# Causal masking of the running-max scores moved from the tensor engine to the vector engine, with one head per job and re-derived ring banks

A Trainium2 kernel in raw Bass, reviewed for correctness before it was run.

## The reference

~~~python
import numpy as np
import jax
import jax.numpy as jnp
def _softmax(x, axis=-1):
    return jax.nn.softmax(x, axis=axis)
def _gelu(x):
    return jax.nn.gelu(x, approximate=True)
def _silu(x):
    return jax.nn.silu(x)
def _sigmoid(x):
    return jax.nn.sigmoid(x)
def _layernorm(x, axis=-1, eps=1e-05):
    m = jnp.mean(x, axis=axis, keepdims=True)
    v = jnp.var(x, axis=axis, keepdims=True)
    return (x - m) / jnp.sqrt(v + eps)
def _scatter_add(tgt, idx, src, axis=0):
    return tgt.at[idx].add(src)
def _segment_sum(src, seg, n):
    return jax.ops.segment_sum(src, seg, n)
kernel_name = 'mk_sandwich_d1_jaxref_r4_7fc7d1'
def setup_inputs(seed: int=0):
    np.random.seed(seed)
    _w = jnp.asarray
    def _L0_attn_setup():
        import jax, jax.numpy as jnp
        import numpy as np
        B, S, D = (2, 512, 256)
        H = 16
        HD = D // H
        SCALE = HD ** (-0.5)
        key = jax.random.key(seed)
        ks = jax.random.split(key, 9)
        init = lambda k, shape: jax.random.normal(k, shape, dtype=jnp.float32) * (1.0 / np.sqrt(shape[-1]))
        return {'x': jax.random.normal(ks[0], (B, S, D), dtype=jnp.float32), 'wq': init(ks[1], (D, D)), 'bq': jnp.zeros((D,), jnp.float32), 'wk': init(ks[2], (D, D)), 'bk': jnp.zeros((D,), jnp.float32), 'wv': init(ks[3], (D, D)), 'bv': jnp.zeros((D,), jnp.float32), 'wo': init(ks[4], (D, D)), 'bo': jnp.zeros((D,), jnp.float32)}
    _L0_attn_in = _L0_attn_setup()
    def _L0_ffn_setup():
        import jax, jax.numpy as jnp
        import numpy as np
        TOP_K = 2
        key = jax.random.key(seed)
        ks = jax.random.split(key, 6)
        B, S, D, E = (8, 1024, 256, 8)
        s = 1.0 / np.sqrt(D)
        return {'x': jax.random.normal(ks[0], (B, S, D), dtype=jnp.float32), 'Wr': jax.random.normal(ks[1], (D, E), dtype=jnp.float32) * s, 'br': jnp.zeros((E,), dtype=jnp.float32), 'W1': jax.random.normal(ks[2], (E, D, D), dtype=jnp.float32) * s, 'b1': jnp.zeros((E, D), dtype=jnp.float32), 'W2': jax.random.normal(ks[3], (E, D, D), dtype=jnp.float32) * s, 'b2': jnp.zeros((E, D), dtype=jnp.float32)}
    _L0_ffn_in = _L0_ffn_setup()
    _d = {'L0_attn_x': _L0_attn_in['x'], 'L0_attn_wq': _L0_attn_in['wq'], 'L0_attn_bq': _L0_attn_in['bq'], 'L0_attn_wk': _L0_attn_in['wk'], 'L0_attn_bk': _L0_attn_in['bk'], 'L0_attn_wv': _L0_attn_in['wv'], 'L0_attn_bv': _L0_attn_in['bv'], 'L0_attn_wo': _L0_attn_in['wo'], 'L0_attn_bo': _L0_attn_in['bo'], 'L0_ffn_Wr': _L0_ffn_in['Wr'], 'L0_ffn_br': _L0_ffn_in['br'], 'L0_ffn_W1': _L0_ffn_in['W1'], 'L0_ffn_b1': _L0_ffn_in['b1'], 'L0_ffn_W2': _L0_ffn_in['W2'], 'L0_ffn_b2': _L0_ffn_in['b2']}
    _x0 = _d['L0_attn_x']
    _d['L0_attn_x'] = jax.random.normal(jax.random.fold_in(jax.random.key(seed), 1), (4, 2048, 256), dtype=_x0.dtype)
    del _x0
    return _d
def reference(L0_attn_x, L0_attn_wq, L0_attn_bq, L0_attn_wk, L0_attn_bk, L0_attn_wv, L0_attn_bv, L0_attn_wo, L0_attn_bo, L0_ffn_Wr, L0_ffn_br, L0_ffn_W1, L0_ffn_b1, L0_ffn_W2, L0_ffn_b2):
    def _L0_attn_ref(x, wq, bq, wk, bk, wv, bv, wo, bo):
        import jax, jax.numpy as jnp
        import numpy as np
        B, S, D = (2, 512, 256)
        H = 16
        HD = D // H
        SCALE = HD ** (-0.5)
        b, s, d = x.shape
        q = (x @ wq + bq).reshape(b, s, H, HD).transpose(0, 2, 1, 3)
        k = (x @ wk + bk).reshape(b, s, H, HD).transpose(0, 2, 1, 3)
        v = (x @ wv + bv).reshape(b, s, H, HD).transpose(0, 2, 1, 3)
        scores = jnp.einsum('bhqd,bhkd->bhqk', q, k) * SCALE
        causal = jnp.tril(jnp.ones((s, s), dtype=bool))
        scores = jnp.where(causal, scores, -jnp.inf)
        weights = jax.nn.softmax(scores, axis=-1)
        out = jnp.einsum('bhqk,bhkd->bhqd', weights, v)
        out = out.transpose(0, 2, 1, 3).reshape(b, s, d)
        return out @ wo + bo
    def _L0_ffn_ref(x, Wr, br, W1, b1, W2, b2):
        import jax, jax.numpy as jnp
        import numpy as np
        TOP_K = 2
        k = TOP_K
        scores0 = x[:, 0, :] @ Wr + br
        _, idx = jax.lax.top_k(scores0, k)
        W1g, b1g = (W1[idx], b1[idx])
        W2g, b2g = (W2[idx], b2[idx])
        h = jnp.einsum('bsd,bkde->bkse', x, W1g) + b1g[:, :, None, :]
        h = jax.nn.gelu(h, approximate=False)
        o = jnp.einsum('bkse,bkef->bksf', h, W2g) + b2g[:, :, None, :]
        return jnp.sum(o, axis=1) / k
    x = L0_attn_x
    x = x + _layernorm(_L0_attn_ref(_layernorm(x, axis=-1), L0_attn_wq, L0_attn_bq, L0_attn_wk, L0_attn_bk, L0_attn_wv, L0_attn_bv, L0_attn_wo, L0_attn_bo), axis=-1)
    x = x + _layernorm(_L0_ffn_ref(_layernorm(x, axis=-1), L0_ffn_Wr, L0_ffn_br, L0_ffn_W1, L0_ffn_b1, L0_ffn_W2, L0_ffn_b2), axis=-1)
    return x
_drawn_inputs = setup_inputs
def setup_inputs(seed=0):
    import zlib
    import numpy as np
    out = dict(_drawn_inputs(seed))
    spreads = {'L0_attn_bq': (0.0, 0.1),
     'L0_attn_bk': (0.0, 0.1),
     'L0_attn_bv': (0.0, 0.1),
     'L0_attn_bo': (0.0, 0.1),
     'L0_ffn_br': (0.0, 0.1),
     'L0_ffn_b1': (0.0, 0.1),
     'L0_ffn_b2': (0.0, 0.1)}
    factors = {}
    for name, (base, spread) in spreads.items():
        noise = np.random.default_rng([zlib.crc32(name.encode()), seed]).standard_normal(out[name].shape)
        drawn = base * np.exp(spread * noise) if base else spread * noise
        out[name] = jnp.asarray(drawn.astype(out[name].dtype))
    for name, factor in factors.items():
        out[name] = (out[name] * factor).astype(out[name].dtype)
    return out
~~~

## The kernel before

This version passed the check below.

Parts that the change does not touch are left out, as marked.

~~~python
from contextlib import ExitStack
import concourse.bass as bass
from concourse import mybir
F32 = mybir.dt.float32
BF16 = mybir.dt.bfloat16
I32 = mybir.dt.int32
ALU = mybir.AluOpType
ACT = mybir.ActivationFunctionType
AX = mybir.AxisListType
P = 128
B, S, D = 4, 2048, 256
H, HD = 16, 16
E = 8
KD = D // P
CH = 512
TT = CH // P
NC = S // CH
NT = S // P
HG = 4
NG = H // HG
VW = 32
EPS = 1e-5
SCALE = float(HD) ** -0.5
NEG = -1e30
SETS = [[(0, 0), (0, 1), (1, 0), (1, 1)], [(0, 2), (2, 0)]]
HALF = P // 2
KA = HD * len(SETS[0])
KB = HD * len(SETS[1])
HP = HG // 2
class Chain:
    def __init__(self, eng, sem, base):
        self.eng, self.sem, self.base, self.n = eng, sem, base, 0
    def mark(self, ins):
        self.n += 1
        ins.then_inc(self.sem, 1)
    def wait(self):
        self.eng.wait_ge(self.sem, self.base + self.n)
LN_MARKS = 4
class LayerNorm:
# ... lines 40 to 47 left out
    def variance(self, chain, src, var_done):
# ... lines 49 to 60 left out
        chain.wait()
        v.tensor_tensor(self.var[:, :], tmp[:, 3, :], tmp[:, 1, :], ALU.add).then_inc(var_done, 1)
    def root(self, eps, std_done):
        self.nc.scalar.activation(self.std[:, :], self.var[:, :], ACT.Sqrt, bias=eps[:, 0:1],
                                  scale=1.0 / D).then_inc(std_done, 1)
    def normalise(self, chain, src, dst):
        v = self.nc.vector
        chain.mark(v.reciprocal(self.rstd[:, :], self.std[:, :]))
        chain.wait()
        for t in range(TT):
            last = v.tensor_scalar(dst[:, t], src[:, t], self.mean[:, t:t + 1], self.rstd[:, t:t + 1],
                                   ALU.subtract, ALU.mult)
        return last
class Constants:
    IDENT, EPS_SET, BUILT = 2, 3, 9 + E
    LOADS = 4
    def __init__(self, nc, ctx):
        def sb(name, shape, dt):
            return ctx.enter_context(nc.sbuf_tensor(name, shape, dt))
        self.nc = nc
        self.ident = sb("ident", [P, P], F32)
        self.query_of = sb("query_of", [P, P], BF16)
        self.later = sb("later", [P, P], BF16)
        self.eps = sb("eps", [P, 1], F32)
        self.place = sb("place", [1, E], F32)
        self.wo = sb("wo", [P, KD, D], F32)
        self.bo = sb("bo", [P, D], F32)
        self.wr = sb("wr", [P, KD, E], F32)
        self.br = sb("br", [1, E], F32)
        self.set = ctx.enter_context(nc.semaphore("const_set"))
        self.loaded = ctx.enter_context(nc.semaphore("const_loaded"))
    def build_first(self, pool):
        self.nc.gpsimd.memset(self.ident[:, :], 0.0).then_inc(self.set, 1)
        pool.wait_ge(self.set, 1)
        self.nc.gpsimd.affine_select(out=self.ident[:, :], in_=self.ident[:, :], compare_op=ALU.not_equal,
                                     fill=1.0, base=0, pattern=[[-1, P]], channel_multiplier=1
                                     ).then_inc(self.set, 1)
        self.nc.gpsimd.memset(self.eps[:, :], EPS).then_inc(self.set, 1)
    def build_rest(self, pool):
        self.nc.gpsimd.memset(self.query_of[:, :], 0.0).then_inc(self.set, 1)
        self.nc.gpsimd.memset(self.later[:, :], 0.0).then_inc(self.set, 1)
        pool.wait_ge(self.set, 5)
        at = 5
        for step, (to, op, first, fill) in enumerate(((self.query_of, ALU.not_equal, 0, 2.0 ** 70),
                                                      (self.query_of, ALU.not_equal, 1, 1.0))):
            for h in range(2):
                half = to[h * HALF:(h + 1) * HALF, :]
                ins = self.nc.gpsimd.affine_select(out=half, in_=half, compare_op=op, fill=fill, base=first,
                                                   pattern=[[-1, P]], channel_multiplier=2)
            ins.then_inc(self.set, 1)
            at += 1
            pool.wait_ge(self.set, at)
        for to_fill, op, fill in ((1, ALU.not_equal, -2.0 ** -30), (1, ALU.is_ge, -2.0 ** 40)):
            for h in range(2):
                half = self.later[h * HALF:(h + 1) * HALF, :]
                ins = self.nc.gpsimd.affine_select(out=half, in_=half, compare_op=op, fill=fill, base=to_fill,
                                                   pattern=[[-1, P]], channel_multiplier=2)
            ins.then_inc(self.set, 1)
            at += 1
            pool.wait_ge(self.set, at)
        for e in range(E):
            pool.wait_ge(self.set, at + e)
            self.nc.gpsimd.memset(self.place[:, e:e + 1], float(e - E)).then_inc(self.set, 1)
    def load(self, sp, ins):
        sp.dma_start(self.wo[:, :], ins["wo"].rearrange("(k p) n -> p k n", p=P)).then_inc(self.loaded, 16)
        sp.dma_start(self.wr[:, :], ins["wr"].rearrange("(k p) n -> p k n", p=P)).then_inc(self.loaded, 16)
        sp.dma_start(self.bo[:, :], ins["bo"].partition_broadcast(P)).then_inc(self.loaded, 16)
        sp.dma_start(self.br[:, :], ins["br"].unsqueeze(0)).then_inc(self.loaded, 16)
class Chunks:
    def __init__(self, nc, ctx, ins, o_scr, inv_scr):
        def sb(name, shape):
            return ctx.enter_context(nc.sbuf_tensor(name, shape, F32))
        def sem(name):
            return ctx.enter_context(nc.semaphore(name))
# ... lines 135 to 151 left out
    def load_sums(self, sp, q):
# ... lines 153 to 156 left out
        sp.dma_start(self.pair_sums[:, :], self.o_scr[bass.ds(q * 2 * HG, 2 * HG), HD:HD + 1, :]
                     .rearrange("h o (a n) -> h (o a) n", n=2 * HG * S // P)).then_inc(self.sums_ld, 16)
    def invert_sums(self, v, q):
        v.wait_ge(self.sums_ld, (q + 1) * 16)
        self.nc.vector.reciprocal(self.pair_sums[:, :], self.pair_sums[:, :]).then_inc(self.sums_inv, 1)
    def store_inverses(self, sp, q):
        sp.wait_ge(self.sums_inv, q + 1)
# ... lines 164 to 166 left out
    def load_ctx(self, eng, b, c, done):
        for k in range(KD):
            heads = bass.ds(b * H + k * 2 * HG, 2 * HG)
            eng.dma_start(self.cc[:, c, k], self.o_scr[heads, 0:HD, c * CH:(c + 1) * CH]).then_inc(done, 16)
            eng.dma_start(self.inv[:, c, k], self.inv_scr[heads, c * CH:(c + 1) * CH].unsqueeze(1)
                          .to_broadcast([2 * HG, HD, CH])).then_inc(done, 16)
    LOADS = 4
    def load_first(self, eng):
# ... lines 175 to 178 left out
class Groups:
    LOADS = 2 * 2 * sum(map(len, SETS)) + 2
    SET_ONES = 2
    def __init__(self, nc, ctx, qk_scr, v_scr):
        self.nc, self.qk_scr, self.v_scr = nc, qk_scr, v_scr
        self.qT = ctx.enter_context(nc.sbuf_tensor("g_qT", [P, 2, HP, 2, S], BF16))
        self.kT = ctx.enter_context(nc.sbuf_tensor("g_kT", [P, 2, HP, 2, S], BF16))
        self.vS = ctx.enter_context(nc.sbuf_tensor("g_v", [P, 2, NT, HG * VW], F32))
        self.loaded = [ctx.enter_context(nc.semaphore(f"g_loaded{p}")) for p in range(2)]
    def write_ones(self, done):
        for p in range(2):
            row = p * HALF + KB
            self.nc.gpsimd.memset(self.kT[row:row + 1, :, :, 1, :], 1.0).then_inc(done, 1)
    def load(self, sp, at, g):
        for part in range(self.LOADS):
            self.load_part(sp, at, g, part)
    def load_part(self, sp, at, g, part):
        per_side = 2 * sum(map(len, SETS))
        if part < 2 * per_side:
# ... lines 198 to 208 left out
def stage_a(nc, ins, qk_scr, v_scr, consts, groups, chunks):
    with ExitStack() as ctx:
        def sb(name, shape, dt):
            return ctx.enter_context(nc.sbuf_tensor(name, shape, dt))
        def pb(name, shape, dt):
            return ctx.enter_context(nc.psum_tensor(name, shape, dt))
        def sem(name):
            return ctx.enter_context(nc.semaphore(name))
# ... lines 217 to 250 left out
        STORES = 2 * KD + NG
# ... lines 252 to 259 left out
        def _(sp):
            sp.dma_start(x_sb[:, 0], x_t[0]).then_inc(x_ld[0], 16)
            for i, name in enumerate(("wq", "wk", "wv")):
                sp.dma_start(w[:, i], ins[name].rearrange("(k p) n -> p k n", p=P)).then_inc(w_ld, 16)
            with nc.allow_non_contiguous_dma(reason="512 words of bias"):
                for i, name in enumerate(("bq", "bk")):
                    sp.dma_start(bqk[:, i], ins[name].rearrange("(k p) -> p k", p=P)).then_inc(w_ld, 16)
            sp.dma_start(bvb[:, :], ins["bv"].partition_broadcast(P)).then_inc(w_ld, 16)
            sp.dma_start(x_sb[:, 1], x_t[1]).then_inc(x_ld[1], 16)
            def store_v(b, c):
                for g in range(NG):
                    sp.dma_start(v_scr[bass.ds(b * NG + g, 1), c * CH:(c + 1) * CH, :]
                                 .rearrange("a (t p) n -> p (a t) n", p=P),
                                 v_sb[:, c % 2, :, g * HG * VW:(g + 1) * HG * VW]).then_inc(stored[c % 2], 16)
            def body(b, last):
                for c in range(NC):
# ... lines 276 to 283 left out
                    for i, (lo, hi) in enumerate(portions(last, c)):
                        sp.wait_ge(chunk_done, n + 1 + 1 + i)
                        for at in range(lo, hi):
                            t, m = divmod(at, KD)
                            sp.dma_start(qk_scr[t, :, bass.ds(b * D + m * P, P), c * CH:(c + 1) * CH]
                                         .rearrange("s p n -> p s n"), parts[:, p, at]).then_inc(stored[p], 16)
                    if not (last and c == NC - 1):
                        store_v(b, c)
# ... lines 292 to 303 left out
        @block.gpsimd
        def _(pool):
            consts.build_first(pool)
            nc.gpsimd.memset(v_sb[:, :, :, :], 0.0).then_inc(v_set, 1)
            pool.wait_ge(v_set, 1)
            nc.gpsimd.memset(v_sb[:, :, :, :].rearrange("p b t (h e) -> p (b t h) e", e=VW)[:, :, HD:HD + 1],
                             1.0).then_inc(v_set, 1)
            pool.wait_ge(v_set, 2)
            groups.write_ones(v_set)
            pool.wait_ge(v_set, 2 + Groups.SET_ONES)
            consts.build_rest(pool)
        @block.vector
        def _(v):
# ... lines 317 to 361 left out
            v.wait_ge(w_ld, 6 * 16)
            nc.vector.tensor_scalar(bqs[:, :], bqk[:, 0], SCALE, None, ALU.mult).then_inc(b_scaled, 1)
            batches(v, body)
        @block.scalar
        def _(act):
# ... lines 367 to 372 left out
            def body(b, last):
                for c in range(NC):
# ... lines 375 to 377 left out
                    for i in range(2 * KD):
                        act.wait_ge(qk_done, n * 2 * KD + i + 1)
                        t, m = divmod(i, KD)
                        nc.scalar.activation(full[:, i], psQK[:, i], ACT.Identity,
                                             bias=bqs[:, m:m + 1] if t == 0 else bqk[:, 1, m:m + 1],
                                             scale=SCALE if t == 0 else 1.0).then_inc(full_s, 1)
                    if after:
                        copy_xT(*after)
# ... lines 386 to 393 left out
                    for i, (lo, hi) in enumerate(portions(last, c)):
                        act.wait_ge(rest_done, n + 1 + i)
                        nc.scalar.copy(parts[:, p, lo:hi, 1], rest[:, lo:hi]).then_inc(mid_done, 1)
            act.wait_ge(consts.set, consts.EPS_SET)
            for p in range(2):
                act.sem_inc(stored[p], 16)
# ... lines 400 to 405 left out
        def _(pe):
            def turn(b, c):
                pe.wait_ge(xn_done, b * NC + c + 1)
                for k in range(KD):
                    for t in range(TT):
                        ins_ = nc.tensor.transpose(psT[:, k, t * P:(t + 1) * P], xn[:, c % 2, t, k * P:(k + 1) * P],
                                                   ident[:, :])
                ins_.then_inc(turned, 1)
            def body(b, last):
                for c in range(NC):
# ... lines 416 to 418 left out
                    for i in range(2 * KD):
                        t, m = divmod(i, KD)
                        for k in range(KD):
                            ins_ = nc.tensor.matmul(psQK[:, i], w[:, t, k, m * P:(m + 1) * P], xT[:, p, k],
                                                    start=(k == 0), stop=(k == KD - 1))
                        ins_.then_inc(qk_done, 1)
                    if c + 1 < NC:
                        turn(b, c + 1)
# ... lines 427 to 429 left out
                    for t in range(TT):
                        for k in range(KD):
                            ins_ = nc.tensor.matmul(psV[:, t], xT[:, p, k, t * P:(t + 1) * P], w[:, 2, k],
                                                    start=(k == 0), stop=(k == KD - 1))
                    ins_.then_inc(v_done, 1)
            pe.wait_ge(consts.set, consts.IDENT)
            pe.wait_ge(w_ld, 6 * 16)
            pe.sem_inc(chunk_done, 1)
            turn(0, 0)
            batches(pe, body)
GK = sum(TT * (c + 1) for c in range(NC))
BK = 2 * GK
KEY_STEPS = [(g, c, kt) for g in range(2) for c in range(NC) for kt in range(TT * (c + 1))]
PV_LAG = 2
BANKS = 3
PBUF = 4
NPAIR = B * NG // 2
CHUNKS = 2 * NC
SLOTS_OF_STEP = 3
SWITCH = 500
def units(c, qt, pc):
    if pc == c and 0 < qt < 2:
        return [(0, 2), (1, 3)]
    if pc == c and qt == 0 and c > 0:
        return [(0, 2), (1, 3)]
    return [(h,) for h in range(HG)]
def max_jobs():
    jobs = []
    for g in range(2):
        for c in range(NC):
            for qt in range(TT):
                for pc in range(c + 1):
                    for heads in units(c, qt, pc):
                        jobs.append(["max", 0, g, c, qt, pc, heads, False])
            jobs[-1][-1] = True
    ends = [i for i, job in enumerate(jobs) if job[-1]]
    out = []
    for i in range(len(jobs)):
        out.append(tuple(jobs[i]))
        if i - 2 in ends:
            out.append(("turn_max", 0, *jobs[i - 2][2:4]))
        if i == 1:
            out.append(("turn_max", -1, 1, NC - 1))
    return out
MAX_JOBS = max_jobs()
def width(c, qt, pc):
    return min(CH, (TT * c + qt + 1) * P - pc * CH)
def dve_cost(job):
    return 200 if job[0] == "turn_max" else 70 + len(job[6]) * width(*job[3:6])
def pe_cost(job):
    return P * 4 if job[0] == "turn_max" else len(job[6]) * (width(*job[3:6]) // 2 + P * (job[5] == job[3]))
def step_cost(j):
    cols = [0, 0]
    for i, s in enumerate((j, j - PV_LAG)):
        if 0 <= s < BK:
            _, c, kt = KEY_STEPS[s]
            cols[i] = CH - max(0, kt - TT * c) * P
    return [2 * cols[0], 2 * cols[0], 4 * cols[1] + SWITCH * (cols[1] > 0)]
def ends_chunk(s):
    return s + 1 == BK or KEY_STEPS[s + 1][:2] != KEY_STEPS[s][:2]
def pair_jobs(done, until, even=None):
    jobs = [MAX_JOBS[i % len(MAX_JOBS)] for i in range(done, until)]
    jobs = [(x[0], x[1] + i // len(MAX_JOBS), *x[2:]) for i, x in enumerate(jobs, done)]
# ... lines 493 to 515 left out
QUICK = 1.2
SUMS_AT = 4
LOAD_AT = 2
LOAD_STEPS = 13
INVERT_AT = 20
MARGIN = 4
def in_time(steps):
    return all(job[1] * BK + KEY_STEPS.index((job[2], job[3], 0)) >= j + MARGIN
               for j, slots in enumerate(steps) for slot in slots for job in slot if job[0] == "turn_max")
LEAD = next(n for n in range(len(MAX_JOBS)) if in_time(pair_jobs(n, n + len(MAX_JOBS))))
N_LEAD = sum(x[1] == 0 for x in MAX_JOBS[:LEAD])
BODY_JOBS = pair_jobs(LEAD, LEAD + len(MAX_JOBS))
FIRST = next(n for n in range(LEAD + 1) if in_time(pair_jobs(n, LEAD + len(MAX_JOBS), BODY_JOBS)))
FIRST_JOBS = pair_jobs(FIRST, LEAD + len(MAX_JOBS), BODY_JOBS)
LEAD_JOBS = [x for x in MAX_JOBS[:FIRST] if x[1] == 0]
LAST_JOBS = pair_jobs(LEAD, len(MAX_JOBS))
N_BODY = sum(len(slot) for slots in BODY_JOBS for slot in slots)
assert N_BODY % BANKS == 0 and BK % PBUF == 0
def stage_b(nc, consts, groups, chunks):
    with ExitStack() as ctx:
        def sb(name, shape, dt):
            return ctx.enter_context(nc.sbuf_tensor(name, shape, dt))
        def pb(name, shape, dt):
            return ctx.enter_context(nc.psum_tensor(name, shape, dt))
        def sem(name):
            return ctx.enter_context(nc.semaphore(name))
        ident, query_of, later = consts.ident, consts.query_of, consts.later
        qT, kT, vS, loaded = groups.qT, groups.kT, groups.vS, groups.loaded
        prob = sb("b_prob", [P, PBUF, HG, CH], F32)
        pmax = sb("b_pmax", [P, 2, HG * TT, NC], F32)
        nmax = sb("b_nmax", [P, 2, HG * TT], F32)
        nmT = sb("b_nmT", [HG * TT, 2, P], BF16)
        outT, out_stored = chunks.outT, chunks.out_stored
        psS = pb("b_psS", [P, HG, CH], F32)
        ring = pb("b_ring", [P, BANKS, CH], F32)
        psO = pb("b_psO", [P, CH], F32)
        nm_ld = [[sem(f"b_nm{p}{c}") for c in range(NC)] for p in range(2)]
        ring_full = sem("b_ring_full")
        ring_free = sem("b_ring_free")
# ... lines 555 to 561 left out
        LOADS = Groups.LOADS
# ... lines 563 to 571 left out
        def _(sp):
            def place_max(q, g, c, r):
                sp.wait_ge(ring_free, r + 1)
                for h in range(HG):
                    row = h % 2 * HALF + KB
# ... lines 577 to 579 left out
            def store_out(it, g, c):
                sp.wait_ge(out_copied, chunk_index(it, g, c) + 1 + 1)
                sp.dma_start(chunks.o_scr[bass.ds(it * 2 * HG + g * HG, HG), :, c * CH:(c + 1) * CH]
                             .rearrange("h e n -> (h e) n"), outT[:, c % 2]).then_inc(out_stored[c % 2], 16)
            def load_slice(it, j, at, g, n):
                per_step = Groups.LOADS // LOAD_STEPS
                sp.wait_ge(scored, 2 * (it * BK + j))
                for part in range(n * per_step, (n + 1) * per_step):
                    groups.load_part(sp, at, g, part)
            def body(it, steps, last):
                i = len(LEAD_JOBS) if steps is FIRST_JOBS else N_LEAD
                for j, slots in enumerate(steps):
# ... lines 592 to 604 left out
                    if it > 0 and j == LOAD_AT:
                        sp.wait_ge(pv_done, it * BK + PBUF)
                    if not last and j == GK + PV_LAG + 1:
                        sp.wait_ge(pv_done, it * BK + GK + PBUF)
                    if it > 0 and LOAD_AT <= j < LOAD_AT + LOAD_STEPS:
                        load_slice(it, j, it * 2 + 1, 1, j - LOAD_AT)
# ... lines 611 to 618 left out
        @block.gpsimd
        def _(pool):
            def body(it, steps, last):
                for j, (g, c, kt) in enumerate(KEY_STEPS):
                    i = kt - TT * c
                    if i >= 0:
                        pool.wait_ge(exp_done, it * 2 * BK + 2 * (j + 1) + 2)
                        pool.sem_inc(stood, 1)
                        tile = prob[:, j % PBUF, :, i * P:(i + 1) * P]
                        nc.gpsimd.affine_select(out=tile, in_=tile, compare_op=ALU.is_ge, fill=0.0, base=0,
                                                pattern=[[0, HG], [1, P]], channel_multiplier=-1
                                                ).then_inc(masked, 1)
            pairs(pool, body)
        @block.vector
        def _(v):
            def do(job, r, bank, it):
                if job[0] == "max":
                    _, q, g, c, qt, pc, heads, ends = job
                    k = len(heads)
                    w = width(c, qt, pc)
                    v.wait_ge(ring_full, r + 1)
                    nc.vector.tensor_reduce(
                        pmax[:, c % 2].rearrange("p (h t) n -> p h t n", t=TT)[:, heads[0]:heads[-1] + 1:2, qt, pc],
                        ring[:, bank, 0:k * w].rearrange("p (k w) -> p k w", k=k), AX.X, ALU.max).then_inc(ring_free, 1)
                    if ends:
                        v.wait_ge(ring_free, r + 1)
                        nc.vector.tensor_reduce(nmax[:, c % 2], pmax[:, c % 2, :, 0:c + 1], AX.X, ALU.max,
                                                negate=True).then_inc(nm_done, 1)
                else:
                    _, q, g, c = job
                    v.wait_ge(ring_full, r + 1)
                    bg, bc = (g, c - 2) if c >= 2 else (1 - g, c + 2)
                    count = (it + q + (0 if c < 2 and g == 0 else 1)) * 16 * HG
                    if not (isinstance(count, int) and count == 0):
                        v.wait_ge(nm_ld[bg][bc], count)
                    nc.vector.tensor_copy(nmT[:, c % 2], ring[0:HG * TT, bank, 0:P]).then_inc(ring_free, 1)
            def body(it, steps, last):
                i = len(LEAD_JOBS) if steps is FIRST_JOBS else N_LEAD
                for j, slots in enumerate(steps):
                    if j == INVERT_AT and steps is not FIRST_JOBS:
                        chunks.invert_sums(v, it - 1)
                    for job in sum(slots, []):
                        do(job, it * N_BODY + i, i % BANKS, it)
                        i += 1
            for r, job in enumerate(LEAD_JOBS):
                do(job, r, r % BANKS, 0)
            pairs(v, body)
        @block.scalar
        def _(act):
            def body(it, steps, last):
                for j in range(BK + PV_LAG):
                    if j < BK:
                        g, c, kt = KEY_STEPS[j]
                        off = max(0, kt - TT * c) * P
                        act.wait_ge(pv_done, it * BK + j + 1 - PBUF + PBUF)
                        for s in range(2):
                            act.wait_ge(scored, it * 2 * BK + 2 * j + s + 1)
                            nc.scalar.activation(prob[:, j % PBUF, 2 * s:2 * s + 2, off:CH],
                                                 psS[:, 2 * s:2 * s + 2, off:CH], ACT.Exp).then_inc(exp_done, 1)
                    s = j - PV_LAG
                    if s >= 0 and ends_chunk(s):
                        g, c, _ = KEY_STEPS[s]
                        act.wait_ge(pv_done, it * BK + s + 1 + PBUF)
                        before = it * CHUNKS // 2 + g * NC // 2 + c // 2
                        if not (isinstance(before, int) and before == 0):
                            act.wait_ge(out_stored[c % 2], before * 16)
                        nc.scalar.copy(outT[:, c % 2], psO[:, :]).then_inc(out_copied, 1)
            act.sem_inc(exp_done, 2)
            act.sem_inc(out_copied, 1)
            pairs(act, body)
        @block.tensor
        def _(pe):
            def do(job, r, bank, it):
                if not (isinstance(r, int) and r < BANKS):
                    pe.wait_ge(ring_free, r + 1 - BANKS)
                if job[0] == "max":
                    _, q, g, c, qt, pc, heads, ends = job
                    t = TT * c + qt
                    w = width(c, qt, pc)
                    if c == qt == pc == heads[0] == 0:
                        pe.wait_ge(loaded[g], (it + q + 1) * 16 * LOADS)
                    half = heads[0] % 2 * HALF
                    own = slice(half, half + KA)
                    for i, h in enumerate(heads):
                        if pc == c:
                            nc.tensor.matmul(ring[:, bank, (i + 1) * w - P:(i + 1) * w],
                                             query_of[half:half + HALF, :], later[half:half + HALF, :],
                                             start=True, stop=False, skip_group_check=True)
                        ins_ = nc.tensor.matmul(ring[:, bank, i * w:(i + 1) * w],
                                                qT[own, g, h // 2, 0, t * P:(t + 1) * P],
                                                kT[own, g, h // 2, 0, pc * CH:pc * CH + w],
                                                start=pc < c, stop=True, skip_group_check=pc == c)
                    ins_.then_inc(ring_full, 1)
                    return heads[0] % 2
                else:
                    _, q, g, c = job
                    pe.wait_ge(nm_done, chunk_index(it + q, g, c) + 1)
                    nc.tensor.transpose(ring[0:HG * TT, bank, 0:P], nmax[:, c % 2], ident[:, :]
                                        ).then_inc(ring_full, 1)
                    return 1
            def body(it, steps, last):
                i = len(LEAD_JOBS) if steps is FIRST_JOBS else N_LEAD
                behind = 1
                for j, slots in enumerate(steps):
                    for s in range(SLOTS_OF_STEP):
                        if s < 2 and j < BK:
                            g, c, kt = KEY_STEPS[j]
                            off = max(0, kt - TT * c) * P
                            if kt == 0 and s == 0:
                                pe.wait_ge(nm_ld[g][c], (it + 1) * 16 * HG)
                            pe.wait_ge(exp_done, it * 2 * BK + 2 * j + s - 1 + 2)
                            for ab, rows in enumerate((KA, KB + 1)):
                                for p in (1 - behind, behind):
                                    own = slice(p * HALF, p * HALF + rows)
                                    ins_ = nc.tensor.matmul(psS[:, 2 * s + p, off:CH],
                                                            kT[own, g, s, ab, kt * P:(kt + 1) * P],
                                                            qT[own, g, s, ab, c * CH + off:(c + 1) * CH],
                                                            start=ab == 0, stop=ab == 1)
                            ins_.then_inc(scored, 1)
                        jj = j - PV_LAG
                        if s == 2 and 0 <= jj < BK:
# ... lines 740 to 743 left out
                                pe.wait_ge(masked, it * (2 * NT) + diag)
                            else:
                                pe.wait_ge(exp_done, it * 2 * BK + 2 * (jj + 1) + 2)
                            if kt == 0:
                                pe.wait_ge(out_copied, chunk_index(it, g, c) + 1)
                            for h in range(HG):
                                ins_ = nc.tensor.matmul(psO[h * VW:(h + 1) * VW, off:CH],
                                                        vS[:, g, kt, h * VW:(h + 1) * VW],
                                                        prob[:, jj % PBUF, h, off:CH],
                                                        start=(kt == 0), stop=(kt == TT * (c + 1) - 1))
                            ins_.then_inc(pv_done, 1)
                        for job in slots[s]:
                            behind = do(job, it * N_BODY + i, i % BANKS, it)
                            i += 1
            pe.wait_ge(consts.set, consts.BUILT)
            pe.sem_inc(pv_done, PBUF)
            for r, job in enumerate(LEAD_JOBS):
                do(job, r, r % BANKS, 0)
            pairs(pe, body)
def wait_for(eng, sem, count):
    if not (isinstance(count, int) and count <= 0):
        eng.wait_ge(sem, count)
def stage_c(nc, ins, consts, chunks, out):
    with ExitStack() as ctx:
        def sb(name, shape, dt):
            return ctx.enter_context(nc.sbuf_tensor(name, shape, dt))
        def pb(name, shape, dt):
            return ctx.enter_context(nc.psum_tensor(name, shape, dt))
        def sem(name):
            return ctx.enter_context(nc.semaphore(name))
# ... lines 774 to 823 left out
        W_LOADS = 4
        out_t = out.rearrange("b (c t p) d -> (b c) p t d", p=P, t=TT)
        block = ctx.enter_context(nc.Block())
        def ahead(b, c, k):
            b, c = b + (c + k) // NC, (c + k) % NC
            n = b * NC + c
            return None if isinstance(n, int) and not 0 <= n < B * NC else (b, c, n)
        def steps(eng, step):
            for c in range(NC):
                step(-1, c)
# ... lines 834 to 841 left out
        def _(sp):
            def load_experts(b):
# ... lines 844 to 855 left out
                for i in range(2):
                    sp.dma_start(w2e[:, i], ins["w2"][bass.ds(e[i], 1)].rearrange("a (k p) n -> p (a k) n", p=P)
                                 ).then_inc(w2_ld, 16)
                    sp.dma_start(b2e[:, i], ins["b2"][bass.ds(e[i], 1)].rearrange("a d -> (a d)")
                                 .partition_broadcast(P)).then_inc(w2_ld, 16)
            def step(b, c):
                new = ahead(b, c, 4)
                if isinstance(b, int) and b == -1 and c == 1:
# ... lines 864 to 878 left out
        @block.gpsimd
        def _(pool):
            def step(b, c):
                new = ahead(b, c, 4)
                if new:
                    b, c, n = new
                    if not (isinstance(n, int) and n < NC):
                        pool.wait_ge(a_done, n + 1 - NC)
                        if c == 0:
                            pool.wait_ge(chunks.inv_stored, 16 * NPAIR)
                        pool.sem_inc(stood, 1)
                        chunks.load_ctx(pool, b, c, cc_ld[c])
                    if isinstance(n, int) and n < NC:
                        pool.wait_ge(chunks.first_ld, NC * 16 * chunks.LOADS)
                    else:
                        pool.wait_ge(cc_ld[c], b * 16 * chunks.LOADS)
                    pool.sem_inc(stood, 1)
                    nc.gpsimd.tensor_tensor(cc[:, c], cc[:, c], inv[:, c], ALU.mult
# ... lines 897 to 899 left out
        def _(v):
# ... lines 901 to 907 left out
            def add_attention(b, c, n):
# ... lines 909 to 911 left out
                v.wait_ge(x_ld[c % 2], (b * 2 + c // 2 + 1) * 16)
                nc.vector.tensor_tensor(x1[:, c], x_sb[:, c % 2], attn[:, :, :], ALU.add).then_inc(x1_done, 1)
                v.wait_ge(x1_done, n + 1)
                ln_x.variance(Chain(v, chain_x, n * LN_MARKS), x1[:, c], var_x)
# ... lines 916 to 919 left out
            def route(b):
# ... lines 921 to 938 left out
                nc.vector.tensor_scalar(chosen[:, :], best[:, :].rearrange("o (i two) -> o i two", two=2)[:, :, 1],
                                        float(E), None, ALU.add).then_inc(idx_done, 1)
            def experts_end(b, c, n):
                p = c % 2
                if c == 0:
                    v.wait_ge(w2_ld, (b + 1) * 16 * W_LOADS)
                    nc.vector.tensor_scalar(b2half[:, :], b2e[:, 0], 0.5, None, ALU.mult).then_inc(chain_b, 1)
                    v.wait_ge(chain_b, b * 2 + 1)
                    nc.vector.scalar_tensor_tensor(out=b2mean[:, :], in0=b2e[:, 1], scalar=0.5, in1=b2half[:, :],
                                                   op0=ALU.mult, op1=ALU.add).then_inc(chain_b, 1)
                    v.wait_ge(chain_b, b * 2 + 2)
                if isinstance(b, int):
                    v.wait_ge(out_done, n)
                v.wait_ge(o_done, n + 1)
                nc.vector.scalar_tensor_tensor(out=ffn[:, :, :], in0=psO[:, :, :], scalar=0.5,
                                               in1=b2mean[:, :].unsqueeze(1).to_broadcast([P, TT, D]),
                                               op0=ALU.mult, op1=ALU.add).then_inc(o_read, 1)
                v.wait_ge(o_read, n + 1 + 1)
                chain = Chain(v, chain_f, n * LN_MARKS)
# ... lines 958 to 961 left out
                v.wait_ge(stored[p], 16 + (b * 2 + c // 2) * 16)
                nc.vector.tensor_tensor(out_sb[:, p], x1[:, c], ffn[:, :, :], ALU.add).then_inc(out_done, 1)
            def step(b, c):
                first = isinstance(b, int) and b == -1
                if first and c == 1:
                    chunks.invert_sums(v, NPAIR - 1)
                for k, part in ((2, normalise_x1), (1, route), (3, add_attention), (0, experts_end),
# ... lines 969 to 973 left out
                    elif which:
                        part(*which)
            v.wait_ge(consts.set, consts.BUILT)
            v.wait_ge(consts.loaded, 16 * consts.LOADS)
            v.sem_inc(o_read, 1)
            for p in range(2):
# ... lines 980 to 982 left out
        def _(act):
# ... lines 984 to 1000 left out
            def root_ffn(b, c, n):
                act.wait_ge(var_f, n + 1)
                ln_f.root(consts.eps, std_f)
            def step(b, c):
                order = ((0, gelu), (3, root_attn), (3, root_x1), (0, root_ffn), (2, copy_y))
                for k, part in order:
# ... lines 1007 to 1075 left out
def program(nc, ins, out):
    qk_scr = nc.dram_tensor("qk_parts", (2, 3, B * D, S), BF16, kind="Internal").ap()
    v_scr = nc.dram_tensor("v_ones", (B * NG, S, HG * VW), F32, kind="Internal").ap()
    o_scr = nc.dram_tensor("out_sums", (B * H, VW, S), F32, kind="Internal").ap()
    inv_scr = nc.dram_tensor("inverse_sums", (B * H, S), F32, kind="Internal").ap()
# ... lines 1081 to 1088 left out
_NAMES = {"x": "L0_attn_x", "wq": "L0_attn_wq", "bq": "L0_attn_bq", "wk": "L0_attn_wk", "bk": "L0_attn_bk",
          "wv": "L0_attn_wv", "bv": "L0_attn_bv", "wo": "L0_attn_wo", "bo": "L0_attn_bo", "wr": "L0_ffn_Wr",
          "br": "L0_ffn_br", "w1": "L0_ffn_W1", "b1": "L0_ffn_b1", "w2": "L0_ffn_W2", "b2": "L0_ffn_b2"}
def kernel(**inputs):
# ... lines 1093 to 1098 left out
    for short, name in _NAMES.items():
        a = _np.ascontiguousarray(inputs[name])
        arrays[f"in_{name}"] = a
        aps[short] = nc.dram_tensor(f"in_{name}", a.shape, _mybir.dt.from_np(a.dtype), kind="ExternalInput").ap()
    out = nc.dram_tensor("out_0", (B, S, D), F32, kind="ExternalOutput").ap()
# ... lines 1104 to 1107 left out
~~~

## The change

The row-max pass of attention stops adding the causal mask with an extra matmul over `query_of` and `later`. Instead, a float32 mask tile is added and max-reduced by one vector instruction on the diagonal chunk, while off-diagonal chunks keep a plain `tensor_reduce`. Each max job now covers one head, so packing, cost estimates and job tuples become simpler. The PSUM ring bank follows the global job number, so the job count per pair need not be a multiple of the ring depth.

~~~diff
--- before.py
+++ after.py
@@ -71,17 +71,16 @@
             last = v.tensor_scalar(dst[:, t], src[:, t], self.mean[:, t:t + 1], self.rstd[:, t:t + 1],
                                    ALU.subtract, ALU.mult)
         return last
 class Constants:
-    IDENT, EPS_SET, BUILT = 2, 3, 9 + E
+    IDENT, EPS_SET, BUILT = 2, 3, 5 + E
     LOADS = 4
     def __init__(self, nc, ctx):
         def sb(name, shape, dt):
             return ctx.enter_context(nc.sbuf_tensor(name, shape, dt))
         self.nc = nc
         self.ident = sb("ident", [P, P], F32)
-        self.query_of = sb("query_of", [P, P], BF16)
-        self.later = sb("later", [P, P], BF16)
+        self.mask = sb("mask", [P, CH], F32)
         self.eps = sb("eps", [P, 1], F32)
         self.place = sb("place", [1, E], F32)
         self.wo = sb("wo", [P, KD, D], F32)
         self.bo = sb("bo", [P, D], F32)
@@ -96,31 +95,15 @@
                                      fill=1.0, base=0, pattern=[[-1, P]], channel_multiplier=1
                                      ).then_inc(self.set, 1)
         self.nc.gpsimd.memset(self.eps[:, :], EPS).then_inc(self.set, 1)
     def build_rest(self, pool):
-        self.nc.gpsimd.memset(self.query_of[:, :], 0.0).then_inc(self.set, 1)
-        self.nc.gpsimd.memset(self.later[:, :], 0.0).then_inc(self.set, 1)
-        pool.wait_ge(self.set, 5)
-        at = 5
-        for step, (to, op, first, fill) in enumerate(((self.query_of, ALU.not_equal, 0, 2.0 ** 70),
-                                                      (self.query_of, ALU.not_equal, 1, 1.0))):
-            for h in range(2):
-                half = to[h * HALF:(h + 1) * HALF, :]
-                ins = self.nc.gpsimd.affine_select(out=half, in_=half, compare_op=op, fill=fill, base=first,
-                                                   pattern=[[-1, P]], channel_multiplier=2)
-            ins.then_inc(self.set, 1)
-            at += 1
-            pool.wait_ge(self.set, at)
-        for to_fill, op, fill in ((1, ALU.not_equal, -2.0 ** -30), (1, ALU.is_ge, -2.0 ** 40)):
-            for h in range(2):
-                half = self.later[h * HALF:(h + 1) * HALF, :]
-                ins = self.nc.gpsimd.affine_select(out=half, in_=half, compare_op=op, fill=fill, base=to_fill,
-                                                   pattern=[[-1, P]], channel_multiplier=2)
-            ins.then_inc(self.set, 1)
-            at += 1
-            pool.wait_ge(self.set, at)
+        self.nc.gpsimd.memset(self.mask[:, :], 0.0).then_inc(self.set, 1)
+        pool.wait_ge(self.set, 4)
+        diagonal = self.mask[:, CH - P:CH]
+        self.nc.gpsimd.affine_select(out=diagonal, in_=diagonal, compare_op=ALU.is_ge, fill=NEG, base=0,
+                                     pattern=[[-1, P]], channel_multiplier=1).then_inc(self.set, 1)
         for e in range(E):
-            pool.wait_ge(self.set, at + e)
+            pool.wait_ge(self.set, 5 + e)
             self.nc.gpsimd.memset(self.place[:, e:e + 1], float(e - E)).then_inc(self.set, 1)
     def load(self, sp, ins):
         sp.dma_start(self.wo[:, :], ins["wo"].rearrange("(k p) n -> p k n", p=P)).then_inc(self.loaded, 16)
         sp.dma_start(self.wr[:, :], ins["wr"].rearrange("(k p) n -> p k n", p=P)).then_inc(self.loaded, 16)
@@ -446,22 +429,16 @@
 NPAIR = B * NG // 2
 CHUNKS = 2 * NC
 SLOTS_OF_STEP = 3
 SWITCH = 500
-def units(c, qt, pc):
-    if pc == c and 0 < qt < 2:
-        return [(0, 2), (1, 3)]
-    if pc == c and qt == 0 and c > 0:
-        return [(0, 2), (1, 3)]
-    return [(h,) for h in range(HG)]
 def max_jobs():
     jobs = []
     for g in range(2):
         for c in range(NC):
             for qt in range(TT):
                 for pc in range(c + 1):
-                    for heads in units(c, qt, pc):
-                        jobs.append(["max", 0, g, c, qt, pc, heads, False])
+                    for h in range(HG):
+                        jobs.append(["max", 0, g, c, qt, pc, h, False])
             jobs[-1][-1] = True
     ends = [i for i, job in enumerate(jobs) if job[-1]]
     out = []
     for i in range(len(jobs)):
@@ -474,11 +451,11 @@
 MAX_JOBS = max_jobs()
 def width(c, qt, pc):
     return min(CH, (TT * c + qt + 1) * P - pc * CH)
 def dve_cost(job):
-    return 200 if job[0] == "turn_max" else 70 + len(job[6]) * width(*job[3:6])
+    return 200 if job[0] == "turn_max" else 70 + width(*job[3:6]) + 60 * (job[5] == job[3])
 def pe_cost(job):
-    return P * 4 if job[0] == "turn_max" else len(job[6]) * (width(*job[3:6]) // 2 + P * (job[5] == job[3]))
+    return P * 4 if job[0] == "turn_max" else width(*job[3:6]) // 2
 def step_cost(j):
     cols = [0, 0]
     for i, s in enumerate((j, j - PV_LAG)):
         if 0 <= s < BK:
@@ -529,18 +506,18 @@
 FIRST_JOBS = pair_jobs(FIRST, LEAD + len(MAX_JOBS), BODY_JOBS)
 LEAD_JOBS = [x for x in MAX_JOBS[:FIRST] if x[1] == 0]
 LAST_JOBS = pair_jobs(LEAD, len(MAX_JOBS))
 N_BODY = sum(len(slot) for slots in BODY_JOBS for slot in slots)
-assert N_BODY % BANKS == 0 and BK % PBUF == 0
+assert BK % PBUF == 0
 def stage_b(nc, consts, groups, chunks):
     with ExitStack() as ctx:
         def sb(name, shape, dt):
             return ctx.enter_context(nc.sbuf_tensor(name, shape, dt))
         def pb(name, shape, dt):
             return ctx.enter_context(nc.psum_tensor(name, shape, dt))
         def sem(name):
             return ctx.enter_context(nc.semaphore(name))
-        ident, query_of, later = consts.ident, consts.query_of, consts.later
+        ident, mask = consts.ident, consts.mask
         qT, kT, vS, loaded = groups.qT, groups.kT, groups.vS, groups.loaded
         prob = sb("b_prob", [P, PBUF, HG, CH], F32)
         pmax = sb("b_pmax", [P, 2, HG * TT, NC], F32)
         nmax = sb("b_nmax", [P, 2, HG * TT], F32)
@@ -632,15 +609,19 @@
         @block.vector
         def _(v):
             def do(job, r, bank, it):
                 if job[0] == "max":
-                    _, q, g, c, qt, pc, heads, ends = job
-                    k = len(heads)
+                    _, q, g, c, qt, pc, h, ends = job
                     w = width(c, qt, pc)
                     v.wait_ge(ring_full, r + 1)
-                    nc.vector.tensor_reduce(
-                        pmax[:, c % 2].rearrange("p (h t) n -> p h t n", t=TT)[:, heads[0]:heads[-1] + 1:2, qt, pc],
-                        ring[:, bank, 0:k * w].rearrange("p (k w) -> p k w", k=k), AX.X, ALU.max).then_inc(ring_free, 1)
+                    to = pmax[:, c % 2, h * TT + qt, pc:pc + 1]
+                    if pc == c:
+                        ins_ = nc.vector.tensor_tensor_reduce(out=ring[:, bank, 0:w], in0=ring[:, bank, 0:w],
+                                                              in1=mask[:, CH - w:CH], scale=1.0, scalar=-3.0e38,
+                                                              op0=ALU.add, op1=ALU.max, accum_out=to)
+                    else:
+                        ins_ = nc.vector.tensor_reduce(to, ring[:, bank, 0:w], AX.X, ALU.max)
+                    ins_.then_inc(ring_free, 1)
                     if ends:
                         v.wait_ge(ring_free, r + 1)
                         nc.vector.tensor_reduce(nmax[:, c % 2], pmax[:, c % 2, :, 0:c + 1], AX.X, ALU.max,
                                                 negate=True).then_inc(nm_done, 1)
@@ -657,9 +638,9 @@
                 for j, slots in enumerate(steps):
                     if j == INVERT_AT and steps is not FIRST_JOBS:
                         chunks.invert_sums(v, it - 1)
                     for job in sum(slots, []):
-                        do(job, it * N_BODY + i, i % BANKS, it)
+                        do(job, it * N_BODY + i, (it * N_BODY + i) % BANKS, it)
                         i += 1
             for r, job in enumerate(LEAD_JOBS):
                 do(job, r, r % BANKS, 0)
             pairs(v, body)
@@ -691,26 +672,19 @@
             def do(job, r, bank, it):
                 if not (isinstance(r, int) and r < BANKS):
                     pe.wait_ge(ring_free, r + 1 - BANKS)
                 if job[0] == "max":
-                    _, q, g, c, qt, pc, heads, ends = job
+                    _, q, g, c, qt, pc, h, ends = job
                     t = TT * c + qt
                     w = width(c, qt, pc)
-                    if c == qt == pc == heads[0] == 0:
+                    if c == qt == pc == h == 0:
                         pe.wait_ge(loaded[g], (it + q + 1) * 16 * LOADS)
-                    half = heads[0] % 2 * HALF
+                    half = h % 2 * HALF
                     own = slice(half, half + KA)
-                    for i, h in enumerate(heads):
-                        if pc == c:
-                            nc.tensor.matmul(ring[:, bank, (i + 1) * w - P:(i + 1) * w],
-                                             query_of[half:half + HALF, :], later[half:half + HALF, :],
-                                             start=True, stop=False, skip_group_check=True)
-                        ins_ = nc.tensor.matmul(ring[:, bank, i * w:(i + 1) * w],
-                                                qT[own, g, h // 2, 0, t * P:(t + 1) * P],
-                                                kT[own, g, h // 2, 0, pc * CH:pc * CH + w],
-                                                start=pc < c, stop=True, skip_group_check=pc == c)
-                    ins_.then_inc(ring_full, 1)
-                    return heads[0] % 2
+                    nc.tensor.matmul(ring[:, bank, 0:w], qT[own, g, h // 2, 0, t * P:(t + 1) * P],
+                                     kT[own, g, h // 2, 0, pc * CH:pc * CH + w], start=True, stop=True
+                                     ).then_inc(ring_full, 1)
+                    return h % 2
                 else:
                     _, q, g, c = job
                     pe.wait_ge(nm_done, chunk_index(it + q, g, c) + 1)
                     nc.tensor.transpose(ring[0:HG * TT, bank, 0:P], nmax[:, c % 2], ident[:, :]
@@ -752,9 +726,9 @@
                                                         prob[:, jj % PBUF, h, off:CH],
                                                         start=(kt == 0), stop=(kt == TT * (c + 1) - 1))
                             ins_.then_inc(pv_done, 1)
                         for job in slots[s]:
-                            behind = do(job, it * N_BODY + i, i % BANKS, it)
+                            behind = do(job, it * N_BODY + i, (it * N_BODY + i) % BANKS, it)
                             i += 1
             pe.wait_ge(consts.set, consts.BUILT)
             pe.sem_inc(pv_done, PBUF)
             for r, job in enumerate(LEAD_JOBS):
~~~

## The check

The check is the build for the chip, then a run in the instruction-level simulator with its race detector on. The run must end, and the outputs must be finite and agree with the reference within bounds. The ways it can end:

A. it passes
B. a data race: two accesses to the same memory (SBUF, PSUM or DRAM) that nothing orders, a PSUM bank conflict among them
C. a semaphore race: a wait that different increments can meet, or an increment or clear that is not ordered with a wait and can change what the wait sees
D. deadlock or hang: instructions wait on each other for ever, whether the build finds the cycle, the simulator stops, or the run times out
E. NaN or inf turns up in an output or on the way
F. wrong values: finite, but they differ from the reference by more than the check allows
G. a read of memory that was never written or still holds another tile's data, or an access out of bounds
H. the build refuses the kernel: no space, an operand or instruction that the hardware rules do not allow, or a check of the builder such as low-precision accumulation
I. the chip stops the program with an error

## The review, before the run

**Job count and ring banks (least trusted).** Each `g` gives 4 query tiles × (1+2+3+4) chunks × 4 heads = 160 max jobs. Two groups give 320, and eight `turn_max` jobs bring the total to 328. Before the change the total was 2 × 146 + 8 = 300, a multiple of `BANKS = 3`, so `i % BANKS` was a Python constant on every trip.

Now 328 % 3 = 1. The divisibility assert is dropped and the bank becomes `(it * N_BODY + i) % BANKS`.

As arithmetic this is right. The lead jobs use `r % BANKS`. The first body starts at `len(LEAD_JOBS)` and ends at `N_BODY + N_LEAD`, which is where trip 1 starts. The bank is therefore the global `r % 3`, and `pe.wait_ge(ring_free, r + 1 - BANKS)` protects exactly the previous user of that bank.

The doubt is what `it` is. Guards such as `isinstance(r, int) and r < BANKS` and `isinstance(before, int)`, together with the old assert, point to middle trips that run in a hardware loop where `it` is a register expression.

On those trips `bank` is a runtime modulo by 3. It is used as a bare index in `ring[:, bank, 0:w]` (matmul output, vector input and output) and in `ring[0:HG * TT, bank, 0:P]` (transpose output, copy input).

Wherever the visible code indexes by a runtime value it uses `bass.ds(..., 1)` and folds the unit axis away, as in `v_scr[bass.ds(b * NG + g, 1), ...]` and `ins["w2"][bass.ds(e[i], 1)]`. That suggests a bare runtime index is not accepted. No visible on-chip operand is addressed this way. If `pairs` were fully unrolled, the concern would vanish.

**SBUF space.** `mask` takes 2048 bytes per partition and replaces 512, a rise of 1536. Groups take 80 KiB. Visible chunk tiles are about 36.5 KiB. Stage A tiles inferred from use come to about 87 KiB, plus about 5.6 KiB of constants. If nothing aliases, that is close to the usable 208 KiB given by the Trainium skill's SBUF page. `stage_a` receives `chunks`, so aliasing is likely, but the hidden allocations leave this open.

**Constant semaphore.** `build_first` gives 3, the mask memset 4, the select 5, and the place memsets 6 to 13. `BUILT = 5 + E = 13` matches, and each wait equals the increments already issued.

**Mask visibility to the vector engine.** The vector engine has no wait of its own on `consts.set` here. The tensor engine waits on `BUILT` before its first lead job, and the reduction waits on `ring_full`, so the order holds transitively.

**Mask contents.** The select keeps `p - i >= 0` and fills `NEG` elsewhere. `mask[:, CH - w:CH]` puts the triangle on the last 128 columns for every width from 128 to 512. Safe.

**Vector instruction.** One input is in PSUM and one in SBUF, within the limit of one PSUM tensor input in the Trainium skill's PSUM page. The in-place output is float32. The start value -3.0e38 and `NEG` are finite, and each row keeps its diagonal key, so the max is finite.

**pmax and nmax.** `h * TT + qt, pc:pc + 1` names the same cell as the old rearranged slice. `v.wait_ge(ring_free, r + 1)` still orders the last partial max before the `nmax` reduction. Safe.

**PSUM accumulation.** Each score matmul now uses `start=True, stop=True` on at most 512 columns, so no group stays open. Safe.

**Schedule.** Costs keep nearly the old proportions. Group 1's first max job should land near step 20, after the load slices at steps 2 to 14, so no wait cycle is expected. `FIRST` cannot include the `q = -1` turn, because `in_time` rejects it. The hidden body of `pair_jobs` must not take the length of field 6, which is now an integer.

Chances: A 37%, B 4%, C 1%, D 4%, E 1%, F 4%, G 2%, H 46%, I 1%.

Forecast: H

## The result

The version passed the check. It also gave the right result on a Trainium2 chip.

## An earlier try

An earlier version of this change failed with a data race:

~~~text
RaceCondition: Single-core race (core 0)
WRITE(b_with_mask) without proper synchronization with prior op WRITE(b_with_mask) which is DVE instruction #308, but this WRITE is only synchronized with DVE instructions through #307.
Prior Instruction I-3383 : DVE TENSOR_TENSOR_REDUCE_ADD_MAX wait:S[b_ring_full]>=1 out=[dt.float32@b_with_mask_set:[[512, 128], [1, 128]], dt.float32@b_pmax_set:[[128, 128], [1, 1]]] in=[dt.float32@b_ring_set:[[1536, 128], [1, 128]], dt.float32@mask_set+384:[[512, 128], [1, 128]], -300000000000000000000000000000000000000, 1] isa_opcode=174 verify=True op_name=TENSOR_TENSOR_REDUCE_ADD_MAX rd1_en=True subdim=0 shape=CustomDveShape.TTSS imm2=0.0 row=1 perf_max=0 stateful=False 
Current Instruction I-3385 : DVE TENSOR_TENSOR_REDUCE_ADD_MAX wait:S[b_ring_full]>=2 out=[dt.float32@b_with_mask_set:[[512, 128], [1, 128]], dt.float32@b_pmax_set+16:[[128, 128], [1, 1]]] in=[dt.float32@b_ring_set+512:[[1536, 128], [1, 128]], dt.float32@mask_set+384:[[512, 128], [1, 128]], -300000000000000000000000000000000000000, 1] isa_opcode=174 verify=True op_name=TENSOR_TENSOR_REDUCE_ADD_MAX rd1_en=True subdim=0 shape=CustomDveShape.TTSS imm2=0.0 row=1 perf_max=0 stateful=False 
~~~

From that version to this one:

~~~diff
--- before.py
+++ after.py
@@ -516,19 +516,18 @@
             return ctx.enter_context(nc.psum_tensor(name, shape, dt))
         def sem(name):
             return ctx.enter_context(nc.semaphore(name))
         ident, mask = consts.ident, consts.mask
         qT, kT, vS, loaded = groups.qT, groups.kT, groups.vS, groups.loaded
         prob = sb("b_prob", [P, PBUF, HG, CH], F32)
         pmax = sb("b_pmax", [P, 2, HG * TT, NC], F32)
         nmax = sb("b_nmax", [P, 2, HG * TT], F32)
         nmT = sb("b_nmT", [HG * TT, 2, P], BF16)
-        with_mask = sb("b_with_mask", [P, CH], F32)
         outT, out_stored = chunks.outT, chunks.out_stored
         psS = pb("b_psS", [P, HG, CH], F32)
         ring = pb("b_ring", [P, BANKS, CH], F32)
         psO = pb("b_psO", [P, CH], F32)
         nm_ld = [[sem(f"b_nm{p}{c}") for c in range(NC)] for p in range(2)]
         ring_full = sem("b_ring_full")
         ring_free = sem("b_ring_free")
         nm_done = sem("b_nm_done")
         scored = sem("b_scored")
@@ -610,19 +609,19 @@
         @block.vector
         def _(v):
             def do(job, r, bank, it):
                 if job[0] == "max":
                     _, q, g, c, qt, pc, h, ends = job
                     w = width(c, qt, pc)
                     v.wait_ge(ring_full, r + 1)
                     to = pmax[:, c % 2, h * TT + qt, pc:pc + 1]
                     if pc == c:
-                        ins_ = nc.vector.tensor_tensor_reduce(out=with_mask[:, 0:w], in0=ring[:, bank, 0:w],
+                        ins_ = nc.vector.tensor_tensor_reduce(out=ring[:, bank, 0:w], in0=ring[:, bank, 0:w],
                                                               in1=mask[:, CH - w:CH], scale=1.0, scalar=-3.0e38,
                                                               op0=ALU.add, op1=ALU.max, accum_out=to)
                     else:
                         ins_ = nc.vector.tensor_reduce(to, ring[:, bank, 0:w], AX.X, ALU.max)
                     ins_.then_inc(ring_free, 1)
                     if ends:
                         v.wait_ge(ring_free, r + 1)
                         nc.vector.tensor_reduce(nmax[:, c % 2], pmax[:, c % 2, :, 0:c + 1], AX.X, ALU.max,
                                                 negate=True).then_inc(nm_done, 1)
~~~

## Why

**The output of the masked reduction.** This is where the earlier try failed, and it decides the main point. That version wrote the masked scores to one scratch tile, `with_mask[:, 0:w]`. The race report pairs two such writes, one with `wait:S[b_ring_full]>=1` and one with `>=2`. Since `do` waits for `r + 1`, these are jobs 0 and 1. Both are lead jobs: they are the first two entries of `MAX_JOBS`, and `in_time` forces `FIRST` past the `q = -1` turn at index 2.

Job 1 waits only for its own matmul. That matmul needs nothing from job 0, because `pe.wait_ge(ring_free, r + 1 - BANKS)` is skipped for `r < BANKS`. For later jobs the wait reaches back only to job r - 3. Two writes to one tile on one engine were therefore unordered.

The passing version writes back to `ring[:, bank, 0:w]`. Neighbouring jobs now write different banks, and jobs r and r + 3 share one. A chain through the tensor engine orders those two:
- Job r ends with `ins_.then_inc(ring_free, 1)`.
- The matmul of job r + 3 waits for `ring_free` to reach r + 1.
- Its `ring_full` increment releases the vector instruction of job r + 3.

No new wait was needed. The masked scores left in the bank are harmless, because the bank's next user, a score matmul with `start=True` or the transpose of a `turn_max` job, writes the columns that are read next.

**The bank across trips.** There are 320 max jobs and 8 turns, so `N_BODY` is 328, and 328 % 3 = 1. Trip 0 ends at job number `N_LEAD + 327` and trip 1 begins at `N_LEAD + 328`, so `(it * N_BODY + i) % BANKS` continues the rotation. The old `i % BANKS` would have given the last job of one trip and the first job of the next the same bank, while the wait still covered only the job three back. The matmul could then overwrite scores still being reduced (not run).

**Build questions.** The build accepted the bank expression. The earlier try, which has the same expression and 2 KiB per partition more SBUF for `with_mask`, had already reached the race detector. Neither the index nor the space was a fault.

**The mask.** `pattern=[[-1, P]], channel_multiplier=1` keeps p - i >= 0. The score matmul puts queries on partitions and keys on columns, so this is the causal side. `mask[:, CH - w:CH]` puts the triangle on the last 128 columns. Using the signs of the `prob` mask, which has keys on partitions, would have masked the wrong half (not run).

**Visibility of the mask.** The constants raise their semaphore 13 times: 3, then 1, 1 and 8. `BUILT = 5 + E` equals that. The tensor engine waits for it before its first lead job, and the vector engine follows through `ring_full`. The old `9 + E` would have waited for 17 increments (not run).

**Numerics.** `NEG` and -3.0e38 are finite, and each row keeps its diagonal key. The maximum is only a shift: the ones column in the value tile sums the same shifted exponentials, so its bf16 rounding in `nmT` cancels in the quotient.

**Not settled.** The bodies of `pairs` and most of `pair_jobs` are left out, so the loop over the trips itself is not shown.

## On a chip

A simulator pass by itself leaves open whether this two-input vector instruction with an accumulator output behaves the same on silicon. Tensor and vector accesses that meet in one bank and quadrant of PSUM raise an error, by the Trainium skill's PSUM page; the check counts a PSUM bank conflict as a data race, and none was reported. By the code each ring slot is 512 float32 values, one whole bank, so neighbouring jobs use different banks. The version also gave the right result on a Trainium2 chip, which answers the first question for the run that was made.

## The review in hindsight

The forecast was H, and the version passed. The step that went wrong is "That suggests a bare runtime index is not accepted." It turned the absence of an example into a rule. The visible code uses `bass.ds` for runtime offsets into DRAM, but nothing printed forbids an index expression on an on-chip tile. The review also inferred from the `isinstance` guards that `it` is a register on some trips, which the result by itself neither confirms nor refutes. It named the unrolled alternative and still gave H the largest share. The review left that point unsettled, so it deserved a smaller share than a fault that could be worked out.

The SBUF estimate was likewise left open; the build settled it.

What can be checked of the rest stands. The review counted 300 against 328 jobs, showed that the global job number keeps the rotation whole over the trip boundary, and matched `BUILT` to its 13 increments. It followed the mask's visibility through `ring_full`, and saw that the `ring_free` wait covers the previous user of a bank. That last point is why writing in place holds where the earlier shared scratch tile did not. Those steps answered the data-ordering questions it raised and supported A.

## What to carry to other kernels

When an instruction gains an output that nobody reads, treat it as a buffer all the same: two writes on one engine to a shared scratch tile were reported as a race. Writing back into a ring slot can reuse the handshake that already guards that slot; check that the release comes from the instruction that does the write, that the slot's next producer waits for that release, and that it overwrites what is read next. When the number of jobs per trip changes, check it against the ring depth and derive the slot from the same running number that the waits use.
